# A change to a kernel

A Trainium2 kernel in Tile for eight cores. Each change is traced through the code before it is run; then its result is given, and at the end why.

## The inputs

From the reference program:

~~~python
kernel_name = 'mk_audio_tower_d1_tok_audfeat512_r4_81dd2d'
~~~

The reference program's inputs, by name, type and shape, before any split over the cores:

~~~text
x: bfloat16 [32, 125, 24]
L0_tok_W: bfloat16 [128, 120]
L0_tok_b: bfloat16 [128]
L0_tok_gamma: bfloat16 [128]
L0_tok_beta: bfloat16 [128]
L0_attn_Wq: bfloat16 [128, 128]
L0_attn_bq: bfloat16 [128]
L0_attn_Wk: bfloat16 [128, 128]
L0_attn_bk: bfloat16 [128]
L0_attn_Wv: bfloat16 [128, 128]
L0_attn_bv: bfloat16 [128]
L0_attn_Wo: bfloat16 [128, 128]
L0_attn_bo: bfloat16 [128]
L0_ffn_gate_w: bfloat16 [16, 128]
L0_ffn_re_w1: bfloat16 [16, 128, 512]
L0_ffn_re_b1: bfloat16 [16, 512]
L0_ffn_re_w2: bfloat16 [16, 512, 128]
L0_ffn_re_b2: bfloat16 [16, 128]
L0_ffn_se_w1: bfloat16 [2, 128, 512]
L0_ffn_se_b1: bfloat16 [2, 512]
L0_ffn_se_w2: bfloat16 [2, 512, 128]
L0_ffn_se_b2: bfloat16 [2, 128]
~~~

## The kernel

This version passes the check below.

~~~python
import contextlib
import ml_dtypes
import numpy as np
import concourse.bass as bass
import concourse.tile as tile
from concourse import mybir
BF = mybir.dt.bfloat16
F32 = mybir.dt.float32
ACTF = mybir.ActivationFunctionType
OP = mybir.AluOpType
AX = mybir.AxisListType
T, NB, NT, H, F, E, SH = 121, 4, 484, 128, 512, 16, 2
PN = 2 * T
NE = E + SH
ALL8 = [list(range(8))]
def input_shard_spec():
    return {"x": (("core_a", "core_b", "hbm"), None, None)}
def _consts():
    p = np.arange(128)
    ident = np.eye(128, dtype=np.float32)
    cols = np.zeros((128, 8), np.float32)
    cols[:, 0] = (p // 16) % 2 == 0
    cols[:, 1] = (p // 16) % 2 == 1
    cols[:, 2] = -(p % 32 == 16).astype(np.float32)
    cols[:, 3] = -(p % 32 == 0).astype(np.float32)
    cols[:, 4] = p == 127
    cols[:, 5] = -0.5 * (p != 127)
    a = np.concatenate([ident, cols], 1).astype(ml_dtypes.bfloat16)
    blk = (p[:, None] // 16 == p[None, :] // 16).astype(np.float32)
    cen = ident - 1.0 / 128
    cen0 = cen.copy()
    cen0[:, 127] = 0.0
    mean = np.full((128, 128), 1.0 / 128, np.float32)
    b = np.concatenate([blk, cen, cen0, mean], 1).astype(ml_dtypes.bfloat16)
    return a, b
def kernel(tc, ins, outs):
    nc = tc.nc
    V, S, G, PE = nc.vector, nc.scalar, nc.gpsimd, nc.tensor
    out = outs[0]
    ca_np, cb_np = _consts()
    ca_d = nc.inline_tensor(ca_np, name="ca_tab")
    cb_d = nc.inline_tensor(cb_np, name="cb_tab")
    ET = mybir.EngineType
    with contextlib.ExitStack() as st:
        st.enter_context(tc.manual_schedule(engines={ET.PE, ET.Activation, ET.DVE, ET.SP}))
        cp = st.enter_context(tc.sbuf_pool(name="const", bufs=1))
        wp = st.enter_context(tc.sbuf_pool(name="weights", bufs=1))
        fr = cp.tile([T, NB, 120], BF, name="fr")
        nc.sync.dma_start(out=fr[:], in_=bass.AP(ins["x"][:, :, :].tensor, 0, [[24, T], [3000, NB], [1, 120]]))
        ca = cp.tile([128, 136], BF, name="ca")
        nc.scalar.dma_start(out=ca[:], in_=ca_d[:, :])
        idb = ca[:, 0:128]
        wc = cp.tile([128, 120], BF, name="wc")
        nc.sync.dma_start(out=wc[:], in_=ins["L0_tok_W"][:, :])
        vecs = cp.tile([128, 8], BF, name="vecs")
        def ldvec(eng, i, k):
            eng.dma_start(out=vecs[:, i : i + 1], in_=ins[k][:].rearrange("(p o) -> p o", o=1))
        ldvec(nc.scalar, 0, "L0_tok_b")
        S.preload_act_table_set("natural_log_exp_and_others")
        for i, k in enumerate(("L0_tok_gamma", "L0_tok_beta", "L0_attn_bq", "L0_attn_bk", "L0_attn_bv", "L0_attn_bo")):
            ldvec(G, i + 1, k)
        cb = cp.tile([128, 512], BF, name="cb")
        nc.sync.dma_start(out=cb[:], in_=cb_d[:, :])
        blk, cen, cen0, onem = (cb[:, 128 * i : 128 * i + 128] for i in range(4))
        wa = cp.tile([128, 4, 128], BF, name="wa")
        for i, k in enumerate("qkvo"):
            nc.sync.dma_start(out=wa[:, i, :], in_=ins["L0_attn_W" + k][:, :])
        gw = cp.tile([16, 128], BF, name="gw")
        nc.sync.dma_start(out=gw[:], in_=ins["L0_ffn_gate_w"][:, :])
        w1 = wp.tile([128, NE, F], BF, name="w1")
        w1b = wp.tile([127, NE, F], BF, name="w1b")
        w1p = wp.tile([128, NE, F], BF, name="w1p")
        w2 = wp.tile([128, NE, 4, H], BF, name="w2")
        groups = [("se", 0, 2, 0), ("re", 0, 4, 2), ("re", 4, 8, 6), ("re", 8, 12, 10), ("re", 12, 16, 14)]
        b2 = cp.tile([128, 128], BF, name="b2")
        V.memset(b2[:], 0.0)
        def load_group(pre, lo, hi, s):
            n = hi - lo
            s1 = ins[f"L0_ffn_{pre}_w1"][lo:hi]
            nc.sync.dma_start(out=w1[:, s : s + n, :], in_=s1.rearrange("e p f -> p e f"))
            nc.sync.dma_start(
                out=w1b[:, s : s + n, :],
                in_=bass.AP(s1.tensor, lo * H * F + 127 * F, [[0, 127], [H * F, n], [1, F]]),
            )
            nc.sync.dma_start(out=w1p[127:128, s : s + n, :], in_=ins[f"L0_ffn_{pre}_b1"][lo:hi, :].rearrange("(o e) f -> o e f", o=1))
            nc.sync.dma_start(
                out=w2[:, s : s + n, :, :],
                in_=ins[f"L0_ffn_{pre}_w2"][lo:hi].rearrange("e (p c) h -> p e c h", c=4),
            )
        load_group(*groups[0])
        eps = cp.tile([128, 2], F32, name="eps")
        V.memset(eps[:, 0:1], 1e-5)
        V.memset(eps[:, 1:2], 1e-6)
        eps5, eps6 = eps[:, 0:1], eps[:, 1:2]
        zrow = cp.tile([1, 512], BF, name="zrow")
        V.memset(zrow[:], 0.0)
        PT = cp.tile([128, NB, 8, 128], BF, name="PT")
        V.memset(PT[:, :, :, T:128], 0.0)
        NM = cp.tile([T, NB, 256], BF, name="NM")
        V.memset(NM[:], 0.0)
        vaug = cp.tile([T, NB, 8, 17], BF, name="vaug")
        V.memset(vaug[:], 1.0)
        W18 = cp.tile([T, 4, 128], BF, name="W18")
        V.memset(W18[:], 0.0)
        V.memset(W18[:, :, 16:18], 0.5)
        gbuf = [cp.tile([128, 4, 492], BF, name=f"gb{i}") for i in range(3)]
        for g in gbuf:
            V.memset(g[:, :, NT:492], 0.0)
        wTs = cp.tile([128, 4, 128], BF, name="wTs")
        V.memset(wTs[:], 0.0)
        res = cp.tile([128, 2, 2 * H], BF, name="res")
        V.memset(res[:], 0.0)
        p2 = st.enter_context(tc.psum_pool(name="psL2", bufs=2))
        pa = st.enter_context(tc.psum_pool(name="psA", bufs=2))
        ps = contextlib.ExitStack()
        pb = ps.enter_context(tc.psum_pool(name="psB", bufs=2))
        pc = ps.enter_context(tc.psum_pool(name="psC", bufs=2))
        def mm(o, l, r, start=True, stop=True):
            PE.matmul(o, l, r, start=start, stop=stop)
        hv = [slice(PN * i, PN * i + PN) for i in range(2)]
        h = cp.tile([128, NT], F32, name="h")
        st6 = cp.tile([128, 2, 6], F32, name="st6")
        fT = cp.tile([120, NB, T], BF, name="fT")
        wcT = cp.tile([120, 128], BF, name="wcT")
        vf = cp.tile([128, 8], F32, name="vf")
        cf = cp.tile([128, 8], F32, name="cf")
        idf = cp.tile([128, 128], F32, name="idf")
        me, mo, ce, co, e127, lsc = (cf[:, i : i + 1] for i in range(6))
        cg_, cbe_, bq_, bk_, _, bo_ = (vf[:, i : i + 1] for i in range(1, 7))
        fps = [pb.tile([128, 2, 128], BF, tag="s", name="fps") for q in range(2)]
        wps = pc.tile([128, 128], BF, tag="n", name="wps")
        for b in range(2):
            PE.transpose(fps[0][0:120, b, 0:T], fr[:, b, :], idb[0:T, 0:T])
        PE.transpose(wps[0:120, :], wc[:], idb)
        for b in range(2):
            PE.transpose(fps[1][0:120, b, 0:T], fr[:, 2 + b, :], idb[0:T, 0:T])
        V.tensor_copy(fT[:, 0:2, :], fps[0][0:120, :, 0:T])
        V.tensor_copy(wcT[:], wps[0:120, :])
        V.tensor_copy(fT[:, 2:4, :], fps[1][0:120, :, 0:T])
        V.tensor_copy(vf[:, 0:1], vecs[:, 0:1])
        V.tensor_copy(cf[:], ca[:, 128:136])
        V.tensor_copy(idf[:], idb)
        for q in range(2):
            hps = pa.tile([128, PN], F32, tag="m", name="hps")
            mm(hps[:], wcT[:], fT[:, 2 * q : 2 * q + 2, :].rearrange("p b t -> p (b t)"))
            S.activation(h[:, hv[q]], hps[:], ACTF.Relu, bias=vf[:, 0:1])
            V.bn_stats(st6[:, q, :], h[:, hv[q]])
        stall = cp.tile([128, 8, 12], F32, name="stall")
        with tc.collective(replica_groups=ALL8, shared_outs=[stall[:]], sems=1) as cc:
            (recv,) = cc.sems
            inc = cc.remote_dma_broadcast_einops(stall[:], st6[:].rearrange("p q s -> p (q s)"), remote_sem=recv, repeat="R p f -> S p R f")
            cc.wait_inc(recv, inc, acquire=[stall[:]])
        wT = cp.tile([128, 4, 128], BF, name="wT")
        wTps = pc.tile([128, 4, 128], BF, tag="n", name="wTps")
        for i in range(4):
            PE.transpose(wTps[:, i, :], wa[:, i, :], idb)
        S.activation(wT[:], wTps[:], ACTF.Copy)
        gwf = cp.tile([16, 128], F32, name="gwf")
        gm = cp.tile([16, 2], F32, name="gm")
        V.tensor_copy(vf[:, 1:7], vecs[:, 1:7])
        V.tensor_reduce(gm[:, 0:1], gw[:], AX.X, OP.add)
        V.tensor_scalar(gm[:, 1:2], gm[:, 0:1], 1.0 / 128, None, OP.mult)
        V.tensor_scalar(gwf[:], gw[:], gm[:, 1:2], None, OP.subtract)
        gps = pb.tile([128, 16], F32, tag="s", name="gps")
        PE.transpose(gps[:], gwf[:], idf[0:16, 0:16])
        bops = pb.tile([128, 1], F32, tag="s", name="bops")
        mm(bops[:], wT[:, 3, :], vecs[:, 5:6])
        gwT = cp.tile([128, 16], F32, name="gwT")
        bop = cp.tile([128, 1], F32, name="bop")
        mv = cp.tile([128, 2], F32, name="mv")
        V.bn_aggr(mv[:], stall[:].rearrange("p r s -> p (r s)"))
        AB = cp.tile([128, 8], F32, name="AB")
        S.activation(AB[:, 2:3], mv[:, 1:2], ACTF.Ln, bias=eps5)
        S.activation(AB[:, 3:4], AB[:, 2:3], ACTF.Exp, scale=-0.5)
        V.tensor_copy(w1[0:1, 2, 0:1], mv[0:1, 0:1])
        for g in groups[1:]:
            load_group(*g)
        nc.sync.dma_start(out=b2[0:16, :], in_=ins["L0_ffn_re_b2"][:, :])
        nc.sync.dma_start(out=b2[16:18, :], in_=ins["L0_ffn_se_b2"][:, :])
        V.tensor_tensor(AB[:, 0:1], AB[:, 3:4], cg_, OP.mult)
        V.scalar_tensor_tensor(AB[:, 1:2], mv[:, 0:1], AB[:, 0:1], cbe_, OP.mult, OP.subtract)
        yb = cp.tile([128, NT], BF, name="yb")
        aT = cp.tile([128, NT], BF, name="aT")
        for p in range(2):
            V.tensor_scalar(yb[:, hv[p]], h[:, hv[p]], AB[:, 0:1], AB[:, 1:2], OP.mult, OP.subtract)
        def norm(srcs, nm, row127):
            ycs, sqs, y0s, vps, lvs, rss = [], [], [], [], [], []
            for i, src in enumerate(srcs):
                yc = pb.tile([128, PN], F32, tag="s", name="yc")
                mm(yc[:], cen, src)
                ycs.append(yc)
            for i, src in enumerate(srcs):
                sq = cp.tile([128, PN], BF, name=f"sq{nm}{i}")
                S.activation(sq[:], ycs[i][:], ACTF.Square)
                sqs.append(sq)
                if row127:
                    y0 = pb.tile([128, PN], F32, tag="s", name="y0")
                    mm(y0[:], cen0, src)
                    y0s.append(y0)
                else:
                    y0s.append(ycs[i])
            for i in range(len(srcs)):
                vp = pc.tile([128, PN], F32, tag="n", name="vp")
                mm(vp[:], onem, sqs[i][:])
                lv = cp.tile([128, PN], F32, name=f"lv{nm}{i}")
                rs = cp.tile([128, PN], F32, name=f"rs{nm}{i}")
                S.activation(lv[:], vp[:], ACTF.Ln, bias=eps5)
                S.activation(rs[:], lv[:], ACTF.Exp, scale=lsc if row127 else -0.5)
                rss.append(rs)
            return y0s, rss
        y0s, rss = norm([yb[:, hv[p]] for p in range(2)], "a", False)
        V.tensor_copy(gwT[:], gps[:])
        V.tensor_tensor(bop[:], bops[:], bo_, OP.add)
        V.tensor_tensor(AB[:, 4:5], bop[:], AB[:, 1:2], OP.subtract)
        for s in range(SH):
            V.tensor_tensor(w1p[0:127, s, :], w1[0:127, s, :], w1b[:, s, :], OP.subtract)
        for p in range(2):
            V.tensor_tensor(aT[:, hv[p]], y0s[p][:], rss[p][:], OP.mult)
        yres = cp.tile([128, NT], F32, name="yres")
        kT = cp.tile([128, NT], BF, name="kT")
        qT = cp.tile([128, NT], BF, name="qT")
        ks = cp.tile([128, NT], F32, name="ks")
        kr = cp.tile([128, NT], BF, name="kr")
        qh = cp.tile([128, NT], BF, name="qh")
        km = [cp.tile([128, NT], BF, name=f"km{i}") for i in range(2)]
        qm = [cp.tile([128, NT], BF, name=f"qm{i}") for i in range(2)]
        qa = [cp.tile([128, NT], BF, name=f"qa{i}") for i in range(2)]
        otok = cp.tile([T, NB, 128], BF, name="otok")
        orec = cp.tile([T, NB, 8], F32, name="orec")
        oT = cp.tile([128, NT], BF, name="oT")
        h2 = cp.tile([128, NT], F32, name="h2")
        h2b = cp.tile([128, NT], BF, name="h2b")
        xT = cp.tile([128, NT], BF, name="xT")
        lgs = cp.tile([16, NT], F32, name="lgs")
        qps, ksps, vps = [], [], []
        for p in range(2):
            kps = pa.tile([128, PN], F32, tag="m", name="kps")
            mm(kps[:], wT[:, 1, :], aT[:, hv[p]])
            V.tensor_scalar(kT[:, hv[p]], kps[:], bk_, 0.0, OP.add, OP.max)
            qps.append(pb.tile([128, PN], F32, tag="s", name="qps"))
            mm(qps[p][:], wT[:, 0, :], aT[:, hv[p]])
            S.activation(qT[:, hv[p]], qps[p][:], ACTF.Relu, bias=bq_)
        for p in range(2):
            ksps = pc.tile([128, PN], F32, tag="n", name="ksps")
            mm(ksps[:], blk, kT[:, hv[p]])
            S.activation(ks[:, hv[p]], ksps[:], ACTF.Ln, bias=eps6)
            S.activation(kr[:, hv[p]], ks[:, hv[p]], ACTF.Exp, scale=-1.0)
        for p in range(2):
            vps.append(pa.tile([128, 2, 128], F32, tag="m", name="vps"))
            for b in range(2):
                mm(vps[p][0:T, b, :], aT[:, (2 * p + b) * T : (2 * p + b + 1) * T], wT[:, 2, :])
        for p in range(2):
            S.activation(vaug[:, 2 * p : 2 * p + 2, :, 0:16], vps[p][0:T, :, :].rearrange("p b (h d) -> p b h d", d=16), ACTF.Copy)
        for i, (m, cc_) in enumerate(((me, ce), (mo, co))):
            V.tensor_scalar(km[i][:], kT[:], m, cc_, OP.mult, OP.add)
        for p in range(2):
            V.tensor_tensor(qh[:, hv[p]], qT[:, hv[p]], kr[:, hv[p]], OP.mult)
            for i, m in enumerate((me, mo)):
                V.tensor_scalar(qm[i][:, hv[p]], qh[:, hv[p]], m, None, OP.mult)
        S.activation(yres[:], h[:], ACTF.Identity, bias=AB[:, 4:5], scale=AB[:, 0:1])
        def scores(p, g):
            sp = pb.tile([128, 2, 2, 128], F32, tag="s", name="sp")
            r = slice(32 * g, 32 * g + 32)
            for par in range(2):
                for b in range(2):
                    c = slice((2 * p + b) * T, (2 * p + b + 1) * T)
                    PE.matmul(sp[0:T, b, par, 0:T], qm[par][r, c], kT[r, c], start=True, stop=True, tile_position=(32 * g, 0))
            V.tensor_reduce(NM[:, 2 * p : 2 * p + 2, 32 * g + 16 : 32 * g + 129 : 112], sp[0:T, :, :, 0:T], AX.X, OP.max)
        def addmax(p):
            nmps = pa.tile([128, 2, 2, 128], BF, tag="m", name="nmps")
            for par in range(2):
                for b in range(2):
                    PE.transpose(nmps[:, par, b, 0:T], NM[:, 2 * p + b, par * 128 : par * 128 + 128], idb[0:T, 0:T])
            for par in range(2):
                V.tensor_tensor(
                    qa[par][:, hv[p]].rearrange("p (b t) -> p b t", b=2),
                    nmps[:, par, :, 0:T],
                    qm[par][:, hv[p]].rearrange("p (b t) -> p b t", b=2),
                    OP.add,
                )
        def probs(p, g):
            sp = p2.tile([128, 2, 2, 128], F32, tag="l2", name="sp2")
            r = slice(32 * g, 32 * g + 32)
            for par in range(2):
                for b in range(2):
                    c = slice((2 * p + b) * T, (2 * p + b + 1) * T)
                    PE.matmul(sp[0:T, b, par, 0:T], km[par][r, c], qa[par][r, c], start=True, stop=True, tile_position=(32 * g, 0))
            S.activation(PT[0:T, 2 * p : 2 * p + 2, 2 * g : 2 * g + 2, 0:T], sp[0:T, :, :, 0:T], ACTF.Exp)
        ops = [None, None]
        def pv(p, g):
            if g == 0:
                ops[p] = pc.tile([128, 2, 8, 17], F32, tag="n", name="ops")
            for hh in (2 * g, 2 * g + 1):
                for b in range(2):
                    mm(ops[p][:, b, hh, :], PT[0:T, 2 * p + b, hh, :], vaug[:, 2 * p + b, hh, :])
        def attnout(p):
            c = hv[p]
            bs = slice(2 * p, 2 * p + 2)
            V.reciprocal(orec[:, bs, :], ops[p][0:T, :, :, 16])
            V.tensor_tensor(
                otok[:, bs, :].rearrange("p b (h d) -> p b h d", d=16),
                ops[p][0:T, :, :, 0:16],
                orec[:, bs, :].unsqueeze(3).to_broadcast([T, 2, 8, 16]),
                OP.mult,
            )
            otps = pa.tile([128, 2, 128], BF, tag="m", name="otps")
            for b in range(2):
                PE.transpose(otps[:, b, 0:T], otok[:, 2 * p + b, :], idb[0:T, 0:T])
            V.tensor_copy(oT[:, c].rearrange("c (b t) -> c b t", b=2), otps[:, :, 0:T])
            wops = pa.tile([128, PN], F32, tag="m", name="wops")
            mm(wops[:], wT[:, 3, :], oT[:, c])
            V.tensor_tensor(h2b[:, c], wops[:], yres[:, c], OP.add)
            V.tensor_tensor(h2[:, c], wops[:], yres[:, c], OP.add)
        def jv(t, p):
            return t[:, hv[p]].rearrange("c (q j) -> c j q", j=2)
        lgps = [None, None]
        def ln2(p):
            c = hv[p]
            (y0,), (rs,) = norm([h2b[:, c]], f"b{p}", True)
            V.scalar_tensor_tensor(
                xT[:, c].rearrange("c (j q) -> c q j", j=2),
                y0[:].rearrange("c (q j) -> c q j", j=2),
                e127,
                rs[:].rearrange("c (q j) -> c q j", j=2),
                OP.add,
                OP.mult,
            )
            lgps[p] = pa.tile([16, PN], F32, tag="m", name="lgp")
            mm(lgps[p][:], gwT[:], h2[:, c])
            V.tensor_tensor(lgs[:, c], lgps[p][:], rs[0:16, :], OP.mult)
        for g in range(4):
            scores(0, g)
        scores(1, 0)
        addmax(0)
        for g in range(1, 4):
            scores(1, g)
            probs(0, g - 1)
        probs(0, 3)
        V.tensor_scalar(w2[:, 0:2, :, :], w2[:, 0:2, :, :], 0.5, None, OP.mult)
        for g in range(4):
            pv(0, g)
        addmax(1)
        probs(1, 0)
        probs(1, 1)
        attnout(0)
        probs(1, 2)
        probs(1, 3)
        for g in range(4):
            pv(1, g)
        attnout(1)
        ln2(0)
        ln2(1)
        acc0 = p2.tile([128, 4, 128], F32, tag="l2", name="acc0")
        mm(acc0[:].rearrange("p j h -> p (j h)"), zrow[:, 0:128], zrow[:], True, False)
        for p in range(2):
            for j in range(2):
                mm(acc0[0:T, 2 * p + j, :], jv(h2, p)[:, j, :], idf[:], False, False)
        S.preload_act_table_set("gelu_and_others")
        for s in range(SH, NE):
            G.tensor_tensor(w1p[0:127, s, :], w1[0:127, s, :], w1b[:, s, :], OP.subtract)
        ps.close()
        p1 = st.enter_context(tc.psum_pool(name="psL1", bufs=2))
        lg = cp.tile([T, 4, 16], F32, name="lg")
        t8 = cp.tile([T, 4, 8], F32, name="t8")
        z = cp.tile([T, 4, 16], F32, name="z")
        msk = cp.tile([T, 4, 16], F32, name="msk")
        th = cp.tile([T, 4, 16], F32, name="th")
        den = cp.tile([T, 4, 16], F32, name="den")
        ex = cp.tile([T, 4, 16], F32, name="ex")
        sm = cp.tile([T, 4], F32, name="sm")
        wg = cp.tile([T, 4, 16], F32, name="wg")
        def bc(ap):
            return ap.to_broadcast([T, 4, 16])
        def gate0():
            lps = pa.tile([128, 4, 16], F32, tag="m", name="lps")
            for p in range(2):
                for j in range(2):
                    PE.transpose(lps[0:T, 2 * p + j, :], jv(lgs, p)[:, j, :], idf[0:16, 0:16])
            V.tensor_copy(lg[:], lps[0:T, :, :])
            for j in range(4):
                V.max(t8[:, j, :], lg[:, j, :])
            V.tensor_tensor(z[:], lg[:], bc(t8[:, :, 0:1]), OP.subtract)
            V.tensor_tensor(msk[:], lg[:], bc(t8[:, :, 3:4]), OP.is_ge)
        def gate_exp():
            S.activation(th[:], z[:], ACTF.Tanh, scale=0.5)
        def gate_exp2():
            V.tensor_scalar(den[:], th[:], -1.0, 1.0, OP.mult, OP.add)
            V.reciprocal(den[:], den[:])
            V.scalar_tensor_tensor(ex[:], th[:], 1.0, den[:], OP.add, OP.mult)
        def gate1():
            gate_exp2()
            V.tensor_reduce(sm[:], ex[:], AX.X, OP.add)
            V.reciprocal(sm[:], sm[:])
            V.scalar_tensor_tensor(z[:], ex[:], -1.0, bc(sm[:].unsqueeze(2)), OP.add, OP.mult)
        def gate2():
            gate_exp2()
            V.tensor_tensor(ex[:], ex[:], msk[:], OP.mult)
            V.tensor_reduce(sm[:], ex[:], AX.X, OP.add)
            V.reciprocal(sm[:], sm[:])
            V.tensor_tensor(wg[:], ex[:], bc(sm[:].unsqueeze(2)), OP.mult)
            V.tensor_copy(W18[:, :, 0:16], wg[:])
            w18ps = pa.tile([128, 4, 128], BF, tag="m", name="w18ps")
            for j in range(4):
                PE.transpose(w18ps[:, j, 0:T], W18[:, j, :], idb[0:T, 0:T])
            V.tensor_copy(wTs[:, :, 0:T], w18ps[:, :, 0:T])
        acc = cp.tile([T, 4, 128], F32, name="acc")
        allr = [cp.tile([128, 8, 2 * H], BF, name=f"allr{p}") for p in range(2)]
        ov = out[:, :, :].rearrange("a t h -> (a t h)").rearrange("(r q p f) -> q p r f", r=8, q=2, p=T)
        units = [(s, None) for s in range(NE - 2)] + [(s, p) for p in range(2) for s in (NE - 2, NE - 1)]
        def l1(u):
            s, p = units[u]
            gb = gbuf[u % 3]
            w1v = w1p[:, s, :].rearrange("k (p c) -> k c p", c=4)
            if p is None:
                for hf in range(2):
                    lp = p1.tile([128, 2, 512], F32, tag="l1", name="lp")
                    for c2 in range(2):
                        mm(lp[:, c2, 0:NT], w1v[:, 2 * hf + c2, :], xT[:])
                    S.activation(gb[:, 2 * hf : 2 * hf + 2, 0:NT], lp[:, :, 0:NT], ACTF.Gelu)
            else:
                lp = p1.tile([128, 4, 256], F32, tag="l1", name="lp")
                for c in range(4):
                    mm(lp[:, c, 0:PN], w1v[:, c, :], xT[:, hv[p]])
                S.activation(gb[:, :, hv[p]], lp[:, :, 0:PN], ACTF.Gelu)
        def l2(u, o, js, first, last):
            s = units[u][0]
            gb = gbuf[u % 3]
            for j in js:
                for c in range(4):
                    mm(o[:, j, :], gb[:, c, j * T : j * T + 128], w2[:, s, c, :], first and c == 0, last and c == 3)
        def finish(p):
            with tc.collective(replica_groups=ALL8, shared_outs=[allr[p][:]], sems=1) as cc:
                (recv,) = cc.sems
                inc = cc.remote_dma_broadcast_einops(allr[p][:], res[:, p, :], remote_sem=recv, repeat="R p f -> S p R f")
                cc.wait_inc(recv, inc, acquire=[allr[p][:]])
            if p == 0:
                nc.sync.dma_start(out=ov[p], in_=allr[p][0:T, :, :])
            else:
                nc.sync.dma_start(out=ov[p][:, 0:4, :], in_=allr[p][0:T, 0:4, :])
                nc.scalar.dma_start(out=ov[p][:, 4:8, :], in_=allr[p][0:T, 4:8, :])
        gate0()
        l1(0)
        gate_exp()
        gate1()
        for u, (s, p) in enumerate(units):
            if u + 1 < len(units):
                l1(u + 1)
            if u == 0:
                gate_exp()
                l2(u, acc0, range(4), False, False)
                gate2()
            elif u == 1:
                for j in range(4):
                    l2(u, acc0, [j], False, False)
                    mm(acc0[:, j, :], wTs[:, j, :], b2[:], False, j == 3)
                V.tensor_copy(acc[:], acc0[0:T, :, :])
            else:
                js = range(4) if p is None else range(2 * p, 2 * p + 2)
                o = p2.tile([128, 4, 128], F32, tag="l2", name="o")
                l2(u, o, js, True, True)
                e = s - 2
                for j in js:
                    dst = acc[:, j, :] if s < NE - 1 else res[0:T, j // 2, (j % 2) * H : (j % 2) * H + H]
                    V.scalar_tensor_tensor(dst, o[0:T, j, :], wg[:, j, e : e + 1], acc[:, j, :], OP.mult, OP.add)
                if s == NE - 1:
                    finish(p)
~~~

## The check

Each version is built for the chip and then run in the instruction-level simulator with its race detector on. The run must end, and the outputs must be finite and agree with the reference within bounds. A version can fail by a data race, a semaphore race, a deadlock, NaN or inf, wrong values, a read of memory that it has not written, or a refusal by the build. The simulator fills memory that was never written with NaN and refuses most reads of bytes that still belong to an earlier tile. Tile gives a tile its slot at its first write; tiles of one tag take their slots in the order in which the code first writes them, while other ready work may be reordered; a deadlock over slots is found when the kernel is built.

## Change 1, to the kernel above

~~~diff
--- before.py
+++ after.py
@@ -87,7 +87,6 @@
                 out=w2[:, s : s + n, :, :],
                 in_=ins[f"L0_ffn_{pre}_w2"][lo:hi].rearrange("e (p c) h -> p e c h", c=4),
             )
-        load_group(*groups[0])
         eps = cp.tile([128, 2], F32, name="eps")
         V.memset(eps[:, 0:1], 1e-5)
         V.memset(eps[:, 1:2], 1e-6)
@@ -145,11 +144,16 @@
             mm(hps[:], wcT[:], fT[:, 2 * q : 2 * q + 2, :].rearrange("p b t -> p (b t)"))
             S.activation(h[:, hv[q]], hps[:], ACTF.Relu, bias=vf[:, 0:1])
             V.bn_stats(st6[:, q, :], h[:, hv[q]])
+        V.tensor_copy(w1[0:1, 0, 0:1], st6[0:1, 1, 0:1])
         stall = cp.tile([128, 8, 12], F32, name="stall")
         with tc.collective(replica_groups=ALL8, shared_outs=[stall[:]], sems=1) as cc:
             (recv,) = cc.sems
             inc = cc.remote_dma_broadcast_einops(stall[:], st6[:].rearrange("p q s -> p (q s)"), remote_sem=recv, repeat="R p f -> S p R f")
             cc.wait_inc(recv, inc, acquire=[stall[:]])
+        for g in groups:
+            load_group(*g)
+        nc.sync.dma_start(out=b2[0:16, :], in_=ins["L0_ffn_re_b2"][:, :])
+        nc.sync.dma_start(out=b2[16:18, :], in_=ins["L0_ffn_se_b2"][:, :])
         wT = cp.tile([128, 4, 128], BF, name="wT")
         wTps = pc.tile([128, 4, 128], BF, tag="n", name="wTps")
         for i in range(4):
@@ -163,35 +167,32 @@
         V.tensor_scalar(gwf[:], gw[:], gm[:, 1:2], None, OP.subtract)
         gps = pb.tile([128, 16], F32, tag="s", name="gps")
         PE.transpose(gps[:], gwf[:], idf[0:16, 0:16])
-        bops = pb.tile([128, 1], F32, tag="s", name="bops")
-        mm(bops[:], wT[:, 3, :], vecs[:, 5:6])
+        bops = pb.tile([128, 2], F32, tag="s", name="bops")
+        mm(bops[:, 0:1], wT[:, 3, :], vecs[:, 5:6])
+        mm(bops[:, 1:2], cen, vecs[:, 2:3])
         gwT = cp.tile([128, 16], F32, name="gwT")
-        bop = cp.tile([128, 1], F32, name="bop")
+        bop = cp.tile([128, 2], F32, name="bop")
+        ceng = cp.tile([128, 128], BF, name="ceng")
+        V.tensor_scalar(ceng[:], cen, cg_, None, OP.mult)
         mv = cp.tile([128, 2], F32, name="mv")
         V.bn_aggr(mv[:], stall[:].rearrange("p r s -> p (r s)"))
         AB = cp.tile([128, 8], F32, name="AB")
         S.activation(AB[:, 2:3], mv[:, 1:2], ACTF.Ln, bias=eps5)
         S.activation(AB[:, 3:4], AB[:, 2:3], ACTF.Exp, scale=-0.5)
-        V.tensor_copy(w1[0:1, 2, 0:1], mv[0:1, 0:1])
-        for g in groups[1:]:
-            load_group(*g)
-        nc.sync.dma_start(out=b2[0:16, :], in_=ins["L0_ffn_re_b2"][:, :])
-        nc.sync.dma_start(out=b2[16:18, :], in_=ins["L0_ffn_se_b2"][:, :])
-        V.tensor_tensor(AB[:, 0:1], AB[:, 3:4], cg_, OP.mult)
-        V.scalar_tensor_tensor(AB[:, 1:2], mv[:, 0:1], AB[:, 0:1], cbe_, OP.mult, OP.subtract)
+        V.tensor_copy(bop[:, 1:2], bops[:, 1:2])
         yb = cp.tile([128, NT], BF, name="yb")
         aT = cp.tile([128, NT], BF, name="aT")
         for p in range(2):
-            V.tensor_scalar(yb[:, hv[p]], h[:, hv[p]], AB[:, 0:1], AB[:, 1:2], OP.mult, OP.subtract)
-        def norm(srcs, nm, row127):
+            V.tensor_scalar(yb[:, hv[p]], h[:, hv[p]], mv[:, 0:1], AB[:, 3:4], OP.subtract, OP.mult)
+        def norm(srcs, nm, row127, lhs, bias):
             ycs, sqs, y0s, vps, lvs, rss = [], [], [], [], [], []
             for i, src in enumerate(srcs):
                 yc = pb.tile([128, PN], F32, tag="s", name="yc")
-                mm(yc[:], cen, src)
+                mm(yc[:], lhs, src)
                 ycs.append(yc)
             for i, src in enumerate(srcs):
                 sq = cp.tile([128, PN], BF, name=f"sq{nm}{i}")
-                S.activation(sq[:], ycs[i][:], ACTF.Square)
+                S.activation(sq[:], ycs[i][:], ACTF.Square, **bias)
                 sqs.append(sq)
                 if row127:
                     y0 = pb.tile([128, PN], F32, tag="s", name="y0")
@@ -208,14 +209,14 @@
                 S.activation(rs[:], lv[:], ACTF.Exp, scale=lsc if row127 else -0.5)
                 rss.append(rs)
             return y0s, rss
-        y0s, rss = norm([yb[:, hv[p]] for p in range(2)], "a", False)
+        y0s, rss = norm([yb[:, hv[p]] for p in range(2)], "a", False, ceng[:], dict(bias=bop[:, 1:2]))
         V.tensor_copy(gwT[:], gps[:])
-        V.tensor_tensor(bop[:], bops[:], bo_, OP.add)
-        V.tensor_tensor(AB[:, 4:5], bop[:], AB[:, 1:2], OP.subtract)
-        for s in range(SH):
-            V.tensor_tensor(w1p[0:127, s, :], w1[0:127, s, :], w1b[:, s, :], OP.subtract)
-        for p in range(2):
-            V.tensor_tensor(aT[:, hv[p]], y0s[p][:], rss[p][:], OP.mult)
+        V.tensor_tensor(bop[:, 0:1], bops[:, 0:1], bo_, OP.add)
+        V.tensor_tensor(AB[:, 0:1], AB[:, 3:4], cg_, OP.mult)
+        V.scalar_tensor_tensor(AB[:, 1:2], mv[:, 0:1], AB[:, 0:1], cbe_, OP.mult, OP.subtract)
+        V.tensor_tensor(AB[:, 4:5], bop[:, 0:1], AB[:, 1:2], OP.subtract)
+        for p in range(2):
+            V.scalar_tensor_tensor(aT[:, hv[p]], y0s[p][:], bop[:, 1:2], rss[p][:], OP.add, OP.mult)
         yres = cp.tile([128, NT], F32, name="yres")
         kT = cp.tile([128, NT], BF, name="kT")
         qT = cp.tile([128, NT], BF, name="qT")
@@ -239,10 +240,10 @@
             V.tensor_scalar(kT[:, hv[p]], kps[:], bk_, 0.0, OP.add, OP.max)
             qps.append(pb.tile([128, PN], F32, tag="s", name="qps"))
             mm(qps[p][:], wT[:, 0, :], aT[:, hv[p]])
-            S.activation(qT[:, hv[p]], qps[p][:], ACTF.Relu, bias=bq_)
         for p in range(2):
             ksps = pc.tile([128, PN], F32, tag="n", name="ksps")
             mm(ksps[:], blk, kT[:, hv[p]])
+            S.activation(qT[:, hv[p]], qps[p][:], ACTF.Relu, bias=bq_)
             S.activation(ks[:, hv[p]], ksps[:], ACTF.Ln, bias=eps6)
             S.activation(kr[:, hv[p]], ks[:, hv[p]], ACTF.Exp, scale=-1.0)
         for p in range(2):
@@ -259,18 +260,21 @@
                 V.tensor_scalar(qm[i][:, hv[p]], qh[:, hv[p]], m, None, OP.mult)
         S.activation(yres[:], h[:], ACTF.Identity, bias=AB[:, 4:5], scale=AB[:, 0:1])
         def scores(p, g):
-            sp = pb.tile([128, 2, 2, 128], F32, tag="s", name="sp")
+            sp = (pc if g % 2 else pb).tile([128, 2, 2, 128], F32, tag="n" if g % 2 else "s", name="sp")
             r = slice(32 * g, 32 * g + 32)
             for par in range(2):
                 for b in range(2):
                     c = slice((2 * p + b) * T, (2 * p + b + 1) * T)
                     PE.matmul(sp[0:T, b, par, 0:T], qm[par][r, c], kT[r, c], start=True, stop=True, tile_position=(32 * g, 0))
             V.tensor_reduce(NM[:, 2 * p : 2 * p + 2, 32 * g + 16 : 32 * g + 129 : 112], sp[0:T, :, :, 0:T], AX.X, OP.max)
-        def addmax(p):
-            nmps = pa.tile([128, 2, 2, 128], BF, tag="m", name="nmps")
+        nmp = [None, None]
+        def tmax(p):
+            nmp[p] = nmps = pa.tile([128, 2, 2, 128], BF, tag="m", name="nmps")
             for par in range(2):
                 for b in range(2):
                     PE.transpose(nmps[:, par, b, 0:T], NM[:, 2 * p + b, par * 128 : par * 128 + 128], idb[0:T, 0:T])
+        def addmax(p):
+            nmps = nmp[p]
             for par in range(2):
                 V.tensor_tensor(
                     qa[par][:, hv[p]].rearrange("p (b t) -> p b t", b=2),
@@ -293,8 +297,7 @@
             for hh in (2 * g, 2 * g + 1):
                 for b in range(2):
                     mm(ops[p][:, b, hh, :], PT[0:T, 2 * p + b, hh, :], vaug[:, 2 * p + b, hh, :])
-        def attnout(p):
-            c = hv[p]
+        def ao1(p):
             bs = slice(2 * p, 2 * p + 2)
             V.reciprocal(orec[:, bs, :], ops[p][0:T, :, :, 16])
             V.tensor_tensor(
@@ -303,60 +306,88 @@
                 orec[:, bs, :].unsqueeze(3).to_broadcast([T, 2, 8, 16]),
                 OP.mult,
             )
+        def ao2(p):
             otps = pa.tile([128, 2, 128], BF, tag="m", name="otps")
             for b in range(2):
                 PE.transpose(otps[:, b, 0:T], otok[:, 2 * p + b, :], idb[0:T, 0:T])
-            V.tensor_copy(oT[:, c].rearrange("c (b t) -> c b t", b=2), otps[:, :, 0:T])
+            V.tensor_copy(oT[:, hv[p]].rearrange("c (b t) -> c b t", b=2), otps[:, :, 0:T])
+        def ao3(p):
+            c = hv[p]
             wops = pa.tile([128, PN], F32, tag="m", name="wops")
             mm(wops[:], wT[:, 3, :], oT[:, c])
             V.tensor_tensor(h2b[:, c], wops[:], yres[:, c], OP.add)
             V.tensor_tensor(h2[:, c], wops[:], yres[:, c], OP.add)
         def jv(t, p):
             return t[:, hv[p]].rearrange("c (q j) -> c j q", j=2)
-        lgps = [None, None]
-        def ln2(p):
-            c = hv[p]
-            (y0,), (rs,) = norm([h2b[:, c]], f"b{p}", True)
+        ln = [None, None]
+        def ln2a(p):
+            yc = pb.tile([128, PN], F32, tag="s", name="yc")
+            mm(yc[:], cen, h2b[:, hv[p]])
+            sq = cp.tile([128, PN], BF, name=f"sqb{p}")
+            S.activation(sq[:], yc[:], ACTF.Square)
+            y0 = pb.tile([128, PN], F32, tag="s", name="y0")
+            mm(y0[:], cen0, h2b[:, hv[p]])
+            vp = pc.tile([128, PN], F32, tag="n", name="vp")
+            mm(vp[:], onem, sq[:])
+            lv = cp.tile([128, PN], F32, name=f"lvb{p}")
+            rs = cp.tile([128, PN], F32, name=f"rsb{p}")
+            S.activation(lv[:], vp[:], ACTF.Ln, bias=eps5)
+            S.activation(rs[:], lv[:], ACTF.Exp, scale=lsc)
+            ln[p] = [y0, rs]
+        def ln2b(p):
+            y0, rs = ln[p]
             V.scalar_tensor_tensor(
-                xT[:, c].rearrange("c (j q) -> c q j", j=2),
+                xT[:, hv[p]].rearrange("c (j q) -> c q j", j=2),
                 y0[:].rearrange("c (q j) -> c q j", j=2),
                 e127,
                 rs[:].rearrange("c (q j) -> c q j", j=2),
                 OP.add,
                 OP.mult,
             )
+        lgps = [None, None]
+        def logits(p):
             lgps[p] = pa.tile([16, PN], F32, tag="m", name="lgp")
-            mm(lgps[p][:], gwT[:], h2[:, c])
-            V.tensor_tensor(lgs[:, c], lgps[p][:], rs[0:16, :], OP.mult)
+            mm(lgps[p][:], gwT[:], h2[:, hv[p]])
+        def logits2(p):
+            V.tensor_tensor(lgs[:, hv[p]], lgps[p][:], ln[p][1][0:16, :], OP.mult)
         for g in range(4):
             scores(0, g)
         scores(1, 0)
+        tmax(0)
         addmax(0)
         for g in range(1, 4):
             scores(1, g)
             probs(0, g - 1)
         probs(0, 3)
-        V.tensor_scalar(w2[:, 0:2, :, :], w2[:, 0:2, :, :], 0.5, None, OP.mult)
-        for g in range(4):
-            pv(0, g)
+        pv(0, 0)
+        pv(0, 1)
+        tmax(1)
         addmax(1)
         probs(1, 0)
+        pv(0, 2)
+        pv(0, 3)
+        ao1(0)
         probs(1, 1)
-        attnout(0)
+        ao2(0)
         probs(1, 2)
+        ao3(0)
         probs(1, 3)
         for g in range(4):
             pv(1, g)
-        attnout(1)
-        ln2(0)
-        ln2(1)
-        acc0 = p2.tile([128, 4, 128], F32, tag="l2", name="acc0")
-        mm(acc0[:].rearrange("p j h -> p (j h)"), zrow[:, 0:128], zrow[:], True, False)
-        for p in range(2):
-            for j in range(2):
-                mm(acc0[0:T, 2 * p + j, :], jv(h2, p)[:, j, :], idf[:], False, False)
+        ao1(1)
+        ln2a(0)
+        ao2(1)
+        logits(0)
+        ao3(1)
+        ln2b(0)
+        logits2(0)
+        V.tensor_scalar(w2[:, 0:2, :, :], w2[:, 0:2, :, :], 0.5, None, OP.mult)
+        ln2a(1)
         S.preload_act_table_set("gelu_and_others")
-        for s in range(SH, NE):
+        logits(1)
+        ln2b(1)
+        logits2(1)
+        for s in range(NE):
             G.tensor_tensor(w1p[0:127, s, :], w1[0:127, s, :], w1b[:, s, :], OP.subtract)
         ps.close()
         p1 = st.enter_context(tc.psum_pool(name="psL1", bufs=2))
@@ -399,6 +430,7 @@
             V.reciprocal(sm[:], sm[:])
             V.tensor_tensor(wg[:], ex[:], bc(sm[:].unsqueeze(2)), OP.mult)
             V.tensor_copy(W18[:, :, 0:16], wg[:])
+        def gate3():
             w18ps = pa.tile([128, 4, 128], BF, tag="m", name="w18ps")
             for j in range(4):
                 PE.transpose(w18ps[:, j, 0:T], W18[:, j, :], idb[0:T, 0:T])
@@ -407,7 +439,7 @@
         allr = [cp.tile([128, 8, 2 * H], BF, name=f"allr{p}") for p in range(2)]
         ov = out[:, :, :].rearrange("a t h -> (a t h)").rearrange("(r q p f) -> q p r f", r=8, q=2, p=T)
         units = [(s, None) for s in range(NE - 2)] + [(s, p) for p in range(2) for s in (NE - 2, NE - 1)]
-        def l1(u):
+        def l1(u, mid=None):
             s, p = units[u]
             gb = gbuf[u % 3]
             w1v = w1p[:, s, :].rearrange("k (p c) -> k c p", c=4)
@@ -416,6 +448,8 @@
                     lp = p1.tile([128, 2, 512], F32, tag="l1", name="lp")
                     for c2 in range(2):
                         mm(lp[:, c2, 0:NT], w1v[:, 2 * hf + c2, :], xT[:])
+                    if mid and hf:
+                        mid()
                     S.activation(gb[:, 2 * hf : 2 * hf + 2, 0:NT], lp[:, :, 0:NT], ACTF.Gelu)
             else:
                 lp = p1.tile([128, 4, 256], F32, tag="l1", name="lp")
@@ -438,29 +472,36 @@
             else:
                 nc.sync.dma_start(out=ov[p][:, 0:4, :], in_=allr[p][0:T, 0:4, :])
                 nc.scalar.dma_start(out=ov[p][:, 4:8, :], in_=allr[p][0:T, 4:8, :])
-        gate0()
-        l1(0)
+        acc0 = p2.tile([128, 4, 128], F32, tag="l2", name="acc0")
+        l1(0, gate0)
         gate_exp()
+        mm(acc0[:].rearrange("p j h -> p (j h)"), zrow[:, 0:128], zrow[:], True, False)
+        for p in range(2):
+            for j in range(2):
+                mm(acc0[0:T, 2 * p + j, :], jv(h2, p)[:, j, :], idf[:], False, False)
         gate1()
         for u, (s, p) in enumerate(units):
             if u + 1 < len(units):
                 l1(u + 1)
             if u == 0:
                 gate_exp()
+            if u < 2:
                 l2(u, acc0, range(4), False, False)
-                gate2()
-            elif u == 1:
+                if u == 0:
+                    gate2()
+                continue
+            js = range(4) if p is None else range(2 * p, 2 * p + 2)
+            o = p2.tile([128, 4, 128], F32, tag="l2", name="o")
+            if u == 2:
+                gate3()
+            l2(u, o, js, True, True)
+            if u == 2:
                 for j in range(4):
-                    l2(u, acc0, [j], False, False)
                     mm(acc0[:, j, :], wTs[:, j, :], b2[:], False, j == 3)
                 V.tensor_copy(acc[:], acc0[0:T, :, :])
-            else:
-                js = range(4) if p is None else range(2 * p, 2 * p + 2)
-                o = p2.tile([128, 4, 128], F32, tag="l2", name="o")
-                l2(u, o, js, True, True)
-                e = s - 2
-                for j in js:
-                    dst = acc[:, j, :] if s < NE - 1 else res[0:T, j // 2, (j % 2) * H : (j % 2) * H + H]
-                    V.scalar_tensor_tensor(dst, o[0:T, j, :], wg[:, j, e : e + 1], acc[:, j, :], OP.mult, OP.add)
-                if s == NE - 1:
-                    finish(p)
+            e = s - 2
+            for j in js:
+                dst = acc[:, j, :] if s < NE - 1 else res[0:T, j // 2, (j % 2) * H : (j % 2) * H + H]
+                V.scalar_tensor_tensor(dst, o[0:T, j, :], wg[:, j, e : e + 1], acc[:, j, :], OP.mult, OP.add)
+            if s == NE - 1:
+                finish(p)
~~~

### Trace

1. The hunks in order.
 - `load_group(*groups[0])` leaves the early code.
 - A DVE copy into `w1[0:1, 0, 0:1]` appears after `bn_stats`; all five groups and the `b2` loads follow the first collective on SP.
 - `bops`/`bop` widen to two columns, and `ceng` (128×128 BF) is new.
 - `yb` becomes (h − mean)·rstd; `norm` takes `lhs` and a bias; `aT` adds `bop[:, 1:2]`.
 - The `qT` Relu moves beside `ksps`.
 - Odd-g `sp` moves to `pc`, tag "n".
 - `addmax`, `attnout` and `ln2` are split and interleaved; the routed/shared `w1p` subtractions all go to GpSimd.
 - `gate0` runs inside `l1(0)`; `gate3` splits off `gate2`; `acc0` is first written after `l1(0)`; the `wTs` term moves to u = 2.

2. Loads. Does any DMA overtake the placeholder `V.tensor_copy(w1[0:1, 0, 0:1], st6[0:1, 1, 0:1])`? Group 0 has lo=0, hi=2, s=0, so its `w1` DMA covers that element and is ordered after the copy; the later groups have no such overlap and need none. `st6[:, 1, :]` was written by `bn_stats` for q=1. The value is overwritten, and every `w1` reader comes later. `b2` rows 0..17 are written after the memset and read at u = 2.

3. Algebra of the first norm. Before: AB0 = rstd·γ, AB1 = mean·AB0 − β, yb = h·AB0 − AB1, then `cen`. Now `V.tensor_scalar(yb..., mv[:, 0:1], AB[:, 3:4], OP.subtract, OP.mult)` gives y = (h − mean)·rstd. `ceng[p, m] = cen[p, m]·γ[p]` is the stationary operand, so `yc[m]` = Σ cen[p, m]·γ[p]·y[p]. The second `bops` matmul uses `vecs[:, 2:3]`; the loading loop puts `L0_tok_beta` at i+1 = 2, so column 1 is cen·β. Square takes it as bias and `aT` adds it before multiplying by `rs`: the same quantity. `cg_` is `vf[:, 1]`, copied before `ceng` is formed. AB0, AB1 and AB4 are still computed before `yres` reads them, with `bop[:, 0:1]`.

4. Does the second `start=True` in the `bops` bank damage column 0? The Trainium skill's PSUM page says that the flag clears bits over the bank and quadrants, not data. Column 0 is already complete and nothing accumulates there afterwards. Its value stands.

5. Slots around `norm`. `pb` "s" has two: gps, bops, yc0, yc1. yc0 needs the `gwT` copy; yc1 needs `V.tensor_tensor(bop[:, 0:1], bops[:, 0:1], ...)`. DVE runs yb, gwT copy, bop add, AB ops, aT; none before the bop add needs a yc. Could the write of `bop[:, 0:1]` wait on Square for yc1, which reads `bop[:, 1:2]`? That would be a cycle, but the two columns are disjoint bytes, so overlap-based dependency has no edge. Only tracking by whole tile would make one, and the printed lines do not suggest that. The earlier copy of column 1 precedes Square.

6. Q and K. PE writes qps0, qps1 and then ksps0, ksps1; ACT runs Relu0, Ln0, Exp0, Relu1, Ln1, Exp1. Two `pb` slots hold both qps, so no tile waits on a later ACT item. `kr` and `qT` both precede `qh`.

7. Score tiles. `sp` is 2·2·128·4 = 2048 bytes, one bank. `pb` takes (0,0), (0,2), (1,0), (1,2); `pc` takes (0,1), (0,3), (1,1), (1,3). The first `pc` one reuses ksps0's slot after Ln. Could two row tiles write one bank together? The PSUM page warns of that collision between row tiles. Here each slot change waits for a DVE reduce or an ACT read of the earlier tile, so those matmuls have finished.

8. Interleaved attention. `pc` continues with ops0, ops1, vp b0, vp b1. ops0 needs the reduce of (1,1); vp b0 needs `ao1(0)`; vp b1 needs `ao1(1)`. PE runs pv(0,0), pv(0,1), `tmax(1)`, probs(1,0), pv(0,2), pv(0,3); DVE runs `addmax(1)` and then `ao1(0)`. `tmax(1)` needs all reduces of p=1, issued earlier. pv(0,0) and pv(0,1) read heads 0..3, written by probs(0,0) and probs(0,1). No cycle.

9. `pa` "m": nmps0, nmps1, otps0, wops0, otps1, lgp0, wops1, lgp1, lps, w18ps. otps1 waits on the oT copy of p=0, lgp0 on the h2 add of p=0, wops1 on the oT copy of p=1, lgp1 on the h2 add of p=1, lps on `logits2(0)`, w18ps on `logits2(1)`. Each release stands earlier on DVE than anything needing the new tile.

10. Second norm. `pb`: yc b0, y0 b0, yc b1, y0 b1. yc b1 waits for Square b0, y0 b1 for `ln2b(0)` or Square b1, whichever comes first. DVE reaches `ln2b(0)` after `ao3(1)`; PE has issued otps1, lgp0, wops1 before yc b1. The `w2` scaling on DVE waits only for the group 0 load. `preload_act_table_set("gelu_and_others")` follows the last Ln and Exp in ACT order.

11. Operand legality. GpSimd subtracts s = 0..17 from SBUF to SBUF. `aT` and `logits2` each have one PSUM tensor; the pointer scalar in `aT` is in SBUF. `ceng` adds 256 bytes per partition. `cen` is in `cb`, loaded before.

12. Expert start. `l1(0, gate0)`: PE issues both matmul pairs, then the four lps transposes; ACT issues the first Gelu, the second Gelu, then Tanh. `z` comes from `gate0` on DVE, which needs no second Gelu. psL1 takes 2 slots of 4096 bytes, four banks, after `ps.close()` frees `pb` and `pc`; `ln2b(1)` is the last `pb` reader, and `xT` depends on it anyway.

13. `acc0`. The zrow matmul sets the whole bank, then h2 transposes, l2(0) and l2(1) accumulate. At u = 2 `o` takes the other "l2" slot; gate3 transposes W18 (written by gate2 at u = 0), DVE fills `wTs`, then l2(2), then four `wTs` matmuls, then the `acc` copy. At u = 3 `o` waits for that copy, which waits on nothing later. `acc` precedes its first use; e = s − 2 = 0 at u = 2. Units 16..19 keep js of 0..1 and 2..3, and `continue` skips only u = 0, 1, neither of which calls `finish`.

14. gbuf at u = 2: l1(3) writes buffer 0, last read by l2(0). At u = 19 there is no l1. Nothing is lost by the restructure.

15. Weighing. No wrong value or unordered access was met. The riskiest new access is the `bop[:, 0:1]` write beside Square's read of `bop[:, 1:2]`, closed by the disjoint columns: `V.tensor_tensor(bop[:, 0:1], bops[:, 0:1], bo_, OP.add)`. The small residue is rounding of cen·γ into BF in `ceng`. The expectation is that the version passes.

Verdict before the run: it passes the check (chance of passing: 85 in 100).

### Result

The version passed the check.

## Why change 1 passed

A near version read memory that it had not written, or went out of bounds:

~~~text
concourse.bass_interp.WorkerFailure: Worker process crashed during simulation: 1 (exit code 1), 2 (exit code 1), 3 (exit code 1), 4 (exit code 1), 5 (exit code 1), 6 (exit code 1), 7 (exit code 1), 8 (exit code 1)
Worker 1 raised RuntimeError: Attempt to read data for sbuf tensor z_564 (id: 80) accessed memory that's uninitialized
(The other workers' errors are in this exception's `raised`, and on stderr.)
~~~

From that version to this one:

~~~diff
--- before.py
+++ after.py
@@ -474,6 +474,6 @@
                 nc.scalar.dma_start(out=ov[p][:, 4:8, :], in_=allr[p][0:T, 4:8, :])
         acc0 = p2.tile([128, 4, 128], F32, tag="l2", name="acc0")
-        l1(0, gate_exp)
-        gate0()
+        l1(0, gate0)
+        gate_exp()
         mm(acc0[:].rearrange("p j h -> p (j h)"), zrow[:, 0:128], zrow[:], True, False)
         for p in range(2):
@@ -483,5 +483,7 @@
         for u, (s, p) in enumerate(units):
             if u + 1 < len(units):
-                l1(u + 1, gate_exp if u == 0 else None)
+                l1(u + 1)
+            if u == 0:
+                gate_exp()
             if u < 2:
                 l2(u, acc0, range(4), False, False)
~~~

The near version broke in the gating chain. `gate_exp` is the Tanh that reads `z`; the first writer of `z` is `V.tensor_tensor(z[:], lg[:], bc(t8[:, :, 0:1]), OP.subtract)` in `gate0`. The deciding rule comes from the code and the message: a read such as the Tanh's must come after a write of the same tile in the order the code issues them.

In this version `l1(0, gate0)` calls `gate0` as `mid()` at hf = 1, before the second Gelu, and `gate_exp()` follows. The Tanh therefore has a written `z` to depend on. The near version has `l1(0, gate_exp)` and then `gate0()`: the Tanh is issued inside `l1(0)`, no earlier line writes `z`, and the simulator stops with `sbuf tensor z_564` uninitialized.

The second Tanh reads a `z` that has been written in both: `gate1` has by then rewritten `z` through `V.scalar_tensor_tensor(z[:], ex[:], -1.0, ...)`, and the near version's hook in `l1(1)` comes after `gate1` too. Its relocation is not what the message points to.

The kernel before the change was protected by `gate0()`, `l1(0)`, `gate_exp()` in that order.

The trace in hindsight. The forecast was right. Step 12 decided it for the near version's fault: it puts the lps transposes and `gate0` before the Tanh and takes `z` "from `gate0` on DVE". It did not ask who writes `z` if the hook is exchanged, and step 15 ranked the `bop` columns above it. The pass settles two open doubts for the build and the simulator: the `bop[:, 0:1]` write beside Square's read of `bop[:, 1:2]` makes no slot cycle, and rounding the product of `cen` and γ into the BF tile `ceng` stays within the bounds. Step 5's "the printed lines do not suggest that" rested on a guess about dependency tracking, now borne out. Behaviour on a chip: not run.

To carry over. When a callback is moved into another helper's loop, write out the issue order with the callback expanded and check that every tile it reads has a writer earlier in that order, for each of its calls.
